# A change to a kernel

A Trainium2 kernel in raw Bass. Each change is traced through the code before it is run; then its result is given, and at the end why.

## The inputs

From the reference program:

~~~python
kernel_name = 'mk_sandwich_d1_jaxref_r8_f3b1ac'
~~~

The reference program's inputs, by name, type and shape:

~~~text
L0_attn_hidden_states: float32 [2, 512, 512]
L0_attn_in_proj_w: float32 [10304, 512]
L0_attn_conv_weight: float32 [6144, 4]
L0_attn_conv_bias: float32 [6144]
L0_attn_dt_bias: float32 [64]
L0_attn_A_log: float32 [64]
L0_attn_D: float32 [64]
L0_attn_norm_weight: float32 [4096]
L0_attn_out_proj_w: float32 [512, 4096]
L0_ffn_gate_q: int32 [1792, 512]
L0_ffn_gate_s: float32 [1792, 4]
L0_ffn_up_q: int32 [1792, 512]
L0_ffn_up_s: float32 [1792, 4]
L0_ffn_down_q: int32 [512, 1792]
L0_ffn_down_s: float32 [512, 14]
~~~

## The kernel

This version passes the check below. Parts that the changes do not touch are left out, as marked.

~~~python
from contextlib import ExitStack
import concourse.bass as bass
from concourse import mybir
F32 = mybir.dt.float32
F32R = mybir.dt.float32r
I32 = mybir.dt.int32
ALU = mybir.AluOpType
ACT = mybir.ActivationFunctionType
P = 128
DM = 512
NB, L = 2, 512
T = NB * L
NH, HD, NS = 64, 64, 128
NG = 8
HG = NH // NG
Q = 128
NC = L // Q
NT = T // Q
KT = DM // P
GW = HG * HD
CT = GW // P
NTILE = 2 + 2 * CT
NCONV = 2 + CT
TAPS = 4
NPAR = NCONV * (TAPS + 1) + 2 * CT
PD, PNW = NCONV * (TAPS + 1), NCONV * (TAPS + 1) + CT
FI = 1792
FT = FI // P
# ... lines 29 to 36 stand in the diff
    with ExitStack() as ctx:
        def sem(name):
            return ctx.enter_context(nc.semaphore(name))
        def sb(name, shape, dt, scope=ctx):
# ... lines 41 to 43 left out
        oacc = sb("oacc", [P, NT, DM], F32)
# ... lines 45 to 49 left out
        mhalf = sb("mhalf", [P, 1], F32)
        ident, tri, mask4, ones = (con[:, i, :] for i in range(4))
# ... lines 52 to 54 left out
        wo_hi = sb("wo_hi", [P, CT, DM], F32R, mix)
        wo_lo = sb("wo_lo", [P, CT, DM], F32R, mix)
        w_raw = sb("w_raw", [P, 2, KT * P], F32, mix)
        wo_raw = sb("wo_raw", [P, 2, DM], F32, mix)
        xc = sb("xc", [P, NB, NCONV, L], F32, mix)
        gate = sb("gate", [P, NB, CT, L], F32, mix)
        acc = sb("acc", [P, 2, L], F32, mix)
        th = sb("th", [P, L], F32, mix)
        cumb = sb("cumb", [P, 2, HG, Q], F32, mix)
        ecum = sb("ecum", [P, 2, CT, Q], F32, mix)
        em = sb("em", [P, HG, Q], F32, mix)
        smask = sb("smask", [P, Q], F32, mix)
        btok = sb("btok", [P, NS], F32, mix)
        xdt = sb("xdt", [P, HG, HD], F32, mix)
        xw = sb("xw", [P, HG, HD], F32, mix)
        ybuf = sb("ybuf", [P, CT, Q], F32, mix)
        ysq = sb("ysq", [P, CT * Q], F32, mix)
        zbuf = sb("zbuf", [P, CT, Q], F32, mix)
        z_hi = sb("z_hi", [P, CT, Q], F32R, mix)
        z_lo = sb("z_lo", [P, CT, Q], F32R, mix)
        hst = sb("hst", [P, HG, HD], F32, mix)
        hdec = sb("hdec", [P, HG, HD], F32, mix)
        tab = sb("tab", [P, NU, 4, NC, HG], F32, mix)
        cur = sb("cur", [P, NB, 4, NC, HG], F32, mix)
        par = sb("par", [P, NG, NPAR], F32, mix)
        cpar = sb("cpar", [P, NB, NPAR], F32, mix)
        hp = sb("hp", [NH, 4], F32, mix)
        rms = sb("rms", [P, 2], F32, mix)
# ... lines 83 to 87 left out
        f_s = sb("f_s", [P, 2 * DM], F32, ffn)
        f_hi = sb("f_hi", [P, 2, 2 * DM], F32R, ffn)
        f_lo = sb("f_lo", [P, 2, 2 * DM], F32R, ffn)
        f_th = sb("f_th", [P, 2 * NB, L], F32, ffn)
        xin = sb("xin", [P, 2, DM], F32, ffn)
# ... lines 93 to 99 stand in the diff
        s_ecum = [sem(f"s_ecum{i}") for i in range(2)]
        s_scr = sem("s_scr")
        stats, aggr, var_eps, rstd = (sem(n) for n in ("stats", "aggr", "var_eps", "rstd"))
        const_set = sem("const_set")
        normed, xtp, xt_hi_done, xt_lo_done = (sem(n) for n in ("normed", "xtp", "xt_hi_done", "xt_lo_done"))
        wdt_split, dt_mm, pre_pe, pre_act, pre_dve = (
            sem(n) for n in ("wdt_split", "dt_mm", "pre_pe", "pre_act", "pre_dve"))
        ip_done, tap0, taps, th_done, xc_done = (sem(n) for n in ("ip_done", "tap0", "taps", "th_done", "xc_done"))
        tap_step, pre_step = sem("tap_step"), sem("pre_step")
        w_hi_done, w_lo_done, wo_hi_done, wo_lo_done = (
            sem(n) for n in ("w_hi_done", "w_lo_done", "wo_hi_done", "wo_lo_done"))
        cpar_done, cur_done = sem("cpar_done"), sem("cur_done")
        st_done, xt_done, yd_done, yo_done, dh_done, ssq_done, op_done = (
            sem(n) for n in ("st_done", "xt_done", "yd_done", "yo_done", "dh_done", "ssq_done", "op_done"))
        diff_done, e_done, sq_done, z_hi_done = sem("diff_done"), sem("e_done"), sem("sq_done"), sem("z_hi_done")
        sm_done, bt_done, xdt_done, m_done, yl_done, t1_done, y_done, h_done, z_lo_done = (
            sem(n) for n in ("sm_done", "bt_done", "xdt_done", "m_done", "yl_done", "t1_done", "y_done",
                             "h_done", "z_lo_done"))
        ms_done, oacc_done = sem("ms_done"), sem("oacc_done")
        dx_done, xw_done, hd_done, z_done, ysum_half, ysum, r_done = (
            sem(n) for n in ("dx_done", "xw_done", "hd_done", "z_done", "ysum_half", "ysum", "r_done"))
# ... lines 121 to 127 left out
        def wait(eng, s, n):
            if not isinstance(n, int) or n > 0:
                eng.wait_ge(s, n)
        def groups(eng, body):
            body(0)
            with eng.Fori(1, NG - 1) as g:
                body(g)
            body(NG - 1)
        def pairs(eng, body):
            body(0)
# ... lines 138 to 143 stand in the diff
            for b in range(NB):
                for c in range(NC):
                    more = not (b == NB - 1 and last_group(g))
                    yield b, c, g * NB + b, (g * NB + b) * NC + c, more, (g + b), 1 - b
        def cumb_loads(u, c):
            return u * (NC // 2) + c // 2 + 1
        def ecum_loads(u, c):
            return u + 1 if c == 2 else u * 2 + (c + 1) // 2
        def wait_y(eng, u, q, c):
            if c == 0:
# ... lines 154 to 169 stand in the diff
            sp.dma_start(par[:], parg).then_inc(s_par, 16)
            def load_w(g, n):
                wait(sp, w_hi_done, g * NTILE + n - 1)
                wait(sp, w_lo_done, g * NTILE + n - 1)
                sp.dma_start(w_raw[:, n % 2, :], win[g, :, n, :]).then_inc(s_raw[n % 2], 16)
# ... lines 175 to 178 left out
            def load_chunk(g, b, c, u, q):
                t = b * NC + c
                wait(sp, e_done, q - 1)
                sp.dma_start(cumb[:, c % 2, :, :].rearrange("p h i -> p (h i)"),
                             cum_dram[g, t, :].unsqueeze(0).broadcast_to([P, HG * Q])).then_inc(s_cumb[c % 2], 16)
                if c > 0:
                    wait(sp, y_done, u * (NC - 1) + (0, 0, -1, 1)[c])
                    for par_ in range(2):
                        sp.dma_start(ecum[par_ * HD:(par_ + 1) * HD, c % 2, :, :].rearrange("p h i -> p (h i)"),
                                     ecum_dram[g, t, par_, :].unsqueeze(0).broadcast_to([HD, CT * Q])
                                     ).then_inc(s_ecum[c % 2], 16)
            for n in range(NTILE):
                load_w(0, n)
            for k in range(2):
                load_wo(0, k)
# ... lines 194 to 210 stand in the diff
                            load_wo(g, k)
                    if not last_group(g):
                        for n in range(NTILE):
                            if SPLIT_AT[n] == st + 1:
# ... lines 215 to 237 left out
        def _(pe):
# ... lines 239 to 251 left out
            for b in range(NB):
                s = slice(b * L, (b + 1) * L)
                for k in range(KT):
                    last = split_product(bank[2 + b][:], z_hi[:, k, :], z_lo[:, k, :], xT_hi[:, k, s], xT_lo[:, k, s],
                                         k == 0, k == KT - 1)
                last.then_inc(dt_mm, 1)
            def project(g, b, n, u):
                k0 = u * NTILE + n
                wait(pe, w_hi_done, g * NTILE + n + 1)
                wait(pe, w_lo_done, g * NTILE + n + 1)
                if n < 2:
                    wait(pe, xc_done, k0 - 1)
                elif n - 2 < NCONV:
                    wait(pe, taps, u * NCONV + n - 1)
                else:
                    wait(pe, xc_done, k0 - 1)
                s = slice(b * L, (b + 1) * L)
                for k in range(KT):
# ... lines 270 to 296 stand in the diff
                pe.wait_ge(wo_lo_done, (g + 1) * CT)
                wait(pe, oacc_done, q)
                for k in range(CT):
# ... lines 300 to 322 stand in the diff
                    for h in range(HG):
                        last = nc.tensor.matmul(B_YD[(h % 2) * HD:(h % 2 + 1) * HD, (h // 2) * Q:(h // 2 + 1) * Q],
                                                xdt[:, h, :], em[:, h, :], start=True, stop=True)
                    last.then_inc(yd_done, 1)
                    nd = u * (NC - 1) + c
                    if c > 0:
                        pe.wait_ge(h_done, nd)
                        wait(pe, t1_done, nd - 1)
# ... lines 331 to 337 stand in the diff
                        pe.wait_ge(bt_done, q + 1)
# ... lines 339 to 347 stand in the diff
                wait(pe, xt_lo_done, NT + t - 1)
                for k in range(KT):
                    last = nc.tensor.transpose(bank[t % 2][:, k * P:(k + 1) * P], xin[:, t % 2, k * P:(k + 1) * P],
                                               ident)
                last.then_inc(x2tp, 1)
# ... lines 353 to 382 left out
        def _(act):
            act.wait_ge(s_wdt, 16)
            nc.scalar.activation(z_hi[:], em[:, 0:KT, :], ACT.Copy).then_inc(wdt_split, 1)
            def split_w(g, n):
                act.wait_ge(s_raw[n % 2], (g * (NTILE // 2) + n // 2 + 1) * 16)
                wait(act, ip_done, ((g - 1) * NB + 1) * NTILE + n + 1)
                nc.scalar.activation(w_hi[:, n, :, :].rearrange("p k c -> p (k c)"), w_raw[:, n % 2, :], ACT.Copy
                                     ).then_inc(w_hi_done, 1)
            for t in range(NT):
                act.wait_ge(xtp, t + 1)
                nc.scalar.activation(xT_hi[:, :, t * P:(t + 1) * P], bank[t % 2][:].rearrange("p (k i) -> p k i", k=KT),
                                     ACT.Copy).then_inc(xt_hi_done, 1)
            for n in range(2):
# ... lines 396 to 416 stand in the diff
                if n < NCONV:
                    act.wait_ge(cpar_done, u + 1)
                    wait(act, xc_done, k0 - 1 if n > 1 else (u - 1) * NTILE + NCONV)
                    p0 = n * (TAPS + 1)
                    nc.scalar.activation(acc[:, n % 2, :], bank[n % 2][:], ACT.Identity,
                                         scale=cpar[:, b, p0 + TAPS - 1:p0 + TAPS], bias=cpar[:, b, p0 + TAPS:p0 + TAPS + 1]
# ... lines 423 to 426 left out
            def second_pass(n, u):
                k0 = u * NTILE + n
                act.wait_ge(taps, u * NCONV + n + 1)
                wait(act, xc_done, k0)
                nc.scalar.activation(th[:], acc[:, n % 2, :], ACT.Tanh, scale=0.5).then_inc(th_done, 1)
            def slot(tiles, b, u):
                for n in tiles:
# ... lines 434 to 454 stand in the diff
                        wait(act, op_done, q)
                        for k in range(CT):
# ... lines 457 to 473 stand in the diff
                nc.scalar.activation(xT_hi[:, :, t * P:(t + 1) * P], bank[t % 2][:].rearrange("p (k i) -> p k i", k=KT),
                                     ACT.Copy).then_inc(xt_hi_done, 1)
            def split_f(k, slot_, w):
                act.wait_ge(f_w, k + 1)
                if isinstance(k, int) and k > FT + 1:
# ... lines 479 to 499 left out
        def _(pool):
# ... lines 501 to 505 left out
            def split_w(g, n):
                pool.wait_ge(w_hi_done, g * NTILE + n + 1)
                nc.gpsimd.tensor_tensor(w_lo[:, n, :, :].rearrange("p k c -> p (k c)"), w_raw[:, n % 2, :],
                                        w_hi[:, n, :, :].rearrange("p k c -> p (k c)").bitcast(F32), ALU.subtract
                                        ).then_inc(w_lo_done, 1)
            for t in range(NT):
                power(t)
            pool.wait_ge(wdt_split, 1)
            nc.gpsimd.tensor_tensor(z_lo[:], em[:, 0:KT, :], z_hi[:].bitcast(F32), ALU.subtract).then_inc(wdt_split, 1)
            for n in range(NTILE):
# ... lines 516 to 562 stand in the diff
                pool.wait_ge(f_hi_done, k + 1)
                nc.gpsimd.tensor_tensor(f_lo[:, slot_, 0:w], f_s[:, 0:w], f_hi[:, slot_, 0:w].bitcast(F32), ALU.subtract
                                        ).then_inc(f_lo_done, 1)
            with pool.Fori(0, FT // 2) as j:
# ... lines 567 to 573 left out
        def _(dve):
            def moments(k, src):
                nc.vector.bn_stats(ln_st[:, k, :], src).then_inc(stats, 1)
                dve.wait_ge(stats, k + 1)
                nc.vector.bn_aggr(ln_mv[:, k, :], ln_st[:, k, :]).then_inc(aggr, 1)
                dve.wait_ge(aggr, k + 1)
                nc.vector.tensor_scalar(ln_ve[:, k:k + 1], ln_mv[:, k, 1:2], EPS, None, ALU.add).then_inc(var_eps, 1)
# ... lines 581 to 591 stand in the diff
                    dve.wait_ge(dx_done, q0)
                    dve.wait_ge(e_done, q0)
                    dve.wait_ge(xw_done, (u - 1) * (NC - 1))
# ... lines 595 to 601 stand in the diff
                dve.wait_ge(xt_hi_done, t + 1)
# ... lines 603 to 667 stand in the diff
                    dve.wait_ge(tap0, u * NCONV + n + 1)
                    dve.wait_ge(cpar_done, u + 1)
                    p0 = n * (TAPS + 1)
                    for d in range(1, TAPS):
                        last = nc.vector.scalar_tensor_tensor(
# ... lines 673 to 684 left out
            def second_use(n, b, u):
# ... lines 686 to 689 left out
                nc.vector.scalar_tensor_tensor(out=xc[:, b, n, :], in0=th[:], scalar=1.0, in1=acc[:, n % 2, :],
                                               op0=ALU.add, op1=ALU.mult).then_inc(xc_done, 1)
            def slot(tiles, b, u):
                for n in tiles:
# ... lines 694 to 700 stand in the diff
                nc.vector.tensor_scalar(rms[:, 0:1], B_S[:, 2 * Q:2 * Q + 1], 1.0 / GW, EPS, ALU.mult, ALU.add
                                        ).then_inc(ms_done, 1)
            def gather_out(g, t, q):
                dve.wait_ge(op_done, q + 1)
                dve.wait_ge(r_done, q + 1)
                if isinstance(g, int) and g == 0:
                    nc.vector.tensor_scalar(oacc[:, t, :], B_OP[:], rms[:, 1:2], None, ALU.mult).then_inc(oacc_done, 1)
# ... lines 708 to 750 stand in the diff
                        nc.vector.tensor_tensor(ecum[:, c % 2, :, :], B_YO[:].rearrange("p (k i) -> p k i", k=CT),
                                                ecum[:, c % 2, :, :], ALU.mult).then_inc(t1_done, 1)
                        dve.wait_ge(yl_done, q + 1)
                        dve.wait_ge(t1_done, nd)
                        nc.vector.tensor_tensor(ybuf[:], ybuf[:], ecum[:, c % 2, :, :], ALU.add).then_inc(y_done, 1)
                    if c < NC - 1:
                        dve.wait_ge(dh_done, nd + 1)
                        hflat = hst[:].rearrange("p h d -> p (h d)")
                        if c == 0:
                            wait(dve, yo_done, u * (NC - 1))
                            nc.vector.tensor_copy(hflat, B_DH[:]).then_inc(h_done, 1)
                        else:
# ... lines 763 to 771 stand in the diff
            for t in range(NT):
                dve.wait_ge(oacc_done, NU * NC)
                k = NT + 2 * t
                moments(k, oacc[:, t, :])
# ... lines 776 to 880 left out
~~~

## The check

Each version is built for the chip and then run in the instruction-level simulator with its race detector on. The run must end, and the outputs must be finite and agree with the reference within bounds. A version can fail by a data race, a semaphore race, a deadlock, NaN or inf, wrong values, a read of memory that it has not written, or a refusal by the build. The simulator fills memory that was never written with NaN and refuses most reads of bytes that still belong to an earlier tile.

## Change 1, to the kernel above

~~~diff
--- before.py
+++ after.py
@@ -29,8 +29,8 @@
 EPS = 1e-5
 NU = NB * NG
 DT, WE, CUM, DEC = range(4)
-SLOTS = [([], [0], [1]), ([2], [3], [4]), ([], [5], [6]), ([7], [8], [9])]
-SPLIT_AT = [2, 2, 3, 3, 3, 4, 4, 5, 5, 5]
+SLOTS = [([0], [1]), ([2], [3, 4]), ([5], [6, 7]), ([8], [9])]
+SPLIT_AT = [2, 2, 3, 3, 3, 4, 4, 4, 5, 5]
 def mixer_and_ffn(nc, x, win, wdt, wo, parg, hpar, consts, gu_q, gu_s, dn_q, dn_s, out):
     cum_dram = nc.dram_tensor("cum_dram", [NG, NT, HG * Q], F32, kind="Internal").ap()
     ecum_dram = nc.dram_tensor("ecum_dram", [NG, NT, 2, CT * Q], F32, kind="Internal").ap()
@@ -93,7 +93,8 @@
         ffn.close()
         bank = [ctx.enter_context(nc.psum_tensor(f"bank{i}", [P, DM], F32)) for i in range(8)]
         B_OP, B_DH, B_XT, B_S, B_YD, B_YO = bank[2:8]
-        s_x, s_con, s_par, s_hp, s_wdt = (sem(n) for n in ("s_x", "s_con", "s_par", "s_hp", "s_wdt"))
+        s_x = [sem(f"s_x{t}") for t in range(NT)]
+        s_con, s_par, s_hp, s_wdt = (sem(n) for n in ("s_con", "s_par", "s_hp", "s_wdt"))
         s_raw = [sem(f"s_raw{i}") for i in range(2)]
         s_woraw = [sem(f"s_woraw{i}") for i in range(2)]
         s_cumb = [sem(f"s_cumb{i}") for i in range(2)]
@@ -138,6 +139,8 @@
             with eng.Fori(1, FT // 2 - 1) as j:
                 body(j)
             body(FT // 2 - 1)
+        def following(b, c, u, more):
+            return (b, c + 1, u) if c < NC - 1 else (1 - b, 0, u + 1) if more else None
         def last_group(g):
             return isinstance(g, int) and g == NG - 1
         def steps(g):
@@ -154,16 +157,18 @@
                 eng.wait_ge(yl_done, q + 1)
             else:
                 eng.wait_ge(y_done, u * (NC - 1) + c)
-        xcf = xc[:].rearrange("p b n l -> p (b n l)")
-        gf = gate[:].rearrange("p b n l -> p (b n l)")
-        dt_raw, dt_abs, dt_e1, dt_ln, dt_h, a_h = (xcf[0:NH, k * T:(k + 1) * T] for k in range(6))
-        cum_h, ecum_h = xcf[0:NH, 0:T], xcf[0:NH, T:2 * T]
-        a_tok, cum_tok, diff_tok, w_tok = (gf[:, k * DM:(k + 1) * DM] for k in range(4))
+        cumf = cumb[:].rearrange("p s h i -> p (s h i)")
+        dt_raw, dt_abs = cumf[0:NH, 0:T], cumf[0:NH, T:2 * T]
+        dt_e1 = ecum[:].rearrange("p s k i -> p (s k i)")[0:NH, :]
+        dt_ln = em[:].rearrange("p h i -> p (h i)")[0:NH, :]
+        dt_h, a_h, cum_h, ecum_h = dt_e1, dt_abs, dt_raw, dt_ln
+        a_tok, cum_tok = (v[:].rearrange("p h d -> p (h d)") for v in (xdt, xw))
+        diff_tok, w_tok = ysq[:], zbuf[:].rearrange("p k i -> p (k i)")
         block = ctx.enter_context(nc.Block())
         @block.sync
         def _(sp):
             for t in range(NT):
-                sp.dma_start(oacc[:, t, :], x[t * P:(t + 1) * P, :]).then_inc(s_x, 16)
+                sp.dma_start(oacc[:, t, :], x[t * P:(t + 1) * P, :]).then_inc(s_x[t], 16)
             sp.dma_start(con[:], consts).then_inc(s_con, 16)
             sp.dma_start(em[:, 0:KT, :], wdt).then_inc(s_wdt, 16)
             sp.dma_start(hp[:, 0:2], hpar).then_inc(s_hp, 16)
@@ -194,17 +199,20 @@
             sp.wait_ge(pre_dve, 15)
             for g in range(NG):
                 sp.dma_start(cum_dram[g].rearrange("t (h i) -> h t i", h=HG),
-                             xcf[g * HG:(g + 1) * HG, 0:T].rearrange("h (t i) -> h t i", t=NT)).then_inc(s_scr, 16)
+                             cum_h[g * HG:(g + 1) * HG, :].rearrange("h (t i) -> h t i", t=NT)).then_inc(s_scr, 16)
                 for hh in range(2):
                     sp.dma_start(ecum_dram[g, :, hh, :].rearrange("t (h i) -> h t i", h=CT),
-                                 xcf[g * HG + hh:(g + 1) * HG:2, T:2 * T].rearrange("h (t i) -> h t i", t=NT)
+                                 ecum_h[g * HG + hh:(g + 1) * HG:2, :].rearrange("h (t i) -> h t i", t=NT)
                                  ).then_inc(s_scr, 16)
             sp.wait_ge(s_scr, 16 * 3 * NG)
             load_chunk(0, 0, 0, 0, 0)
+            load_chunk(0, 0, 1, 0, 1)
             def body(g):
                 for b, c, u, q, more, gn, bn in steps(g):
-                    if c < NC - 1 or more:
-                        load_chunk(*((g, b, c + 1, u) if c < NC - 1 else (gn, bn, 0, u + 1)), q + 1)
+                    if c < NC - 2:
+                        load_chunk(g, b, c + 2, u, q + 2)
+                    elif more:
+                        load_chunk(gn, bn, c + 2 - NC, u + 1, q + 2)
                     st = b * NC + c
                     if st == 0:
                         for k in range(2, CT):
@@ -270,27 +278,33 @@
                     last = split_product(bank[n % 2][:], w_hi[:, n, k, :], w_lo[:, n, k, :],
                                          xT_hi[:, k, s], xT_lo[:, k, s], k == 0, k == KT - 1)
                 last.then_inc(ip_done, 1)
+            for n in range(2):
+                project(0, 0, n, 0)
             pe.wait_ge(pre_dve, 6)
             for src, o in ((dt_h, bank[4]), (a_h, bank[5])):
                 for t in range(NT):
                     last = nc.tensor.transpose(o[:, t * NH:(t + 1) * NH], src[:, t * P:(t + 1) * P], ident[0:NH, 0:NH])
                 last.then_inc(pre_pe, 1)
+            project(0, 0, 2, 0)
             pe.wait_ge(pre_dve, 8)
             nc.tensor.matmul(bank[6][:], tri, a_tok, start=True, stop=True).then_inc(pre_pe, 1)
             nc.tensor.matmul(bank[7][:], ones, a_tok, start=True, stop=True).then_inc(pre_pe, 1)
+            project(0, 0, 3, 0)
             pe.wait_ge(pre_dve, 9)
             for t in range(NT):
                 last = nc.tensor.transpose(bank[4 + t // 4][0:NH, (t % 4) * P:(t % 4 + 1) * P],
                                            cum_tok[:, t * NH:(t + 1) * NH], ident)
             last.then_inc(pre_pe, 1)
-            for n in range(NTILE):
+            for n in range(4, NTILE):
                 project(0, 0, n, 0)
-            def out_project(g, q):
+            def sum_squares(q):
                 pe.wait_ge(ysum, q + 1)
-                pe.wait_ge(sm_done, q + 1)
-                pe.wait_ge(bt_done, q + 1)
+                now = q + 1 if isinstance(q, int) and q == NU * NC - 1 else q + 2
+                pe.wait_ge(sm_done, now)
+                pe.wait_ge(bt_done, now)
                 nc.tensor.matmul(B_S[:, 2 * Q:2 * Q + 1], ysq[:, 0:Q], ones[:, 0:1], start=True, stop=True
                                  ).then_inc(ssq_done, 1)
+            def out_project(g, q):
                 pe.wait_ge(z_hi_done, q + 1)
                 pe.wait_ge(z_lo_done, q + 1)
                 pe.wait_ge(wo_hi_done, (g + 1) * CT)
@@ -300,23 +314,22 @@
                     last = split_product(B_OP[:], z_hi[:, k, :], z_lo[:, k, :], wo_hi[:, k, :], wo_lo[:, k, :],
                                          k == 0, k == CT - 1)
                 last.then_inc(op_done, 1)
+            def by_token(b, c, u, q):
+                s = slice(c * Q, (c + 1) * Q)
+                pe.wait_ge(xc_done, u * NTILE + NCONV)
+                wait(pe, ms_done, q - 1)
+                nc.tensor.matmul(B_S[:, 0:Q], xc[:, b, 0, s], xc[:, b, 1, s], start=True, stop=True)
+                nc.tensor.transpose(B_S[:, Q:2 * Q], xc[:, b, 0, s], ident).then_inc(st_done, 1)
+                wait(pe, xdt_done, q)
+                for k in range(CT):
+                    last = nc.tensor.transpose(B_XT[:, k * P:(k + 1) * P], xc[:, b, 2 + k, s], ident)
+                last.then_inc(xt_done, 1)
+            by_token(0, 0, 0, 0)
             def body(g):
                 for b, c, u, q, more, gn, bn in steps(g):
-                    if not (isinstance(q, int) and q == 0):
-                        out_project(g if b or c else g - 1, q - 1)
-                    for n in SLOTS[c][0] if more else []:
-                        project(gn, bn, n, u + 1)
-                    s = slice(c * Q, (c + 1) * Q)
-                    pe.wait_ge(xc_done, u * NTILE + NCONV)
-                    wait(pe, ms_done, q)
-                    nc.tensor.matmul(B_S[:, 0:Q], xc[:, b, 0, s], xc[:, b, 1, s], start=True, stop=True)
-                    nc.tensor.transpose(B_S[:, Q:2 * Q], xc[:, b, 0, s], ident).then_inc(st_done, 1)
-                    wait(pe, xdt_done, q)
-                    for k in range(CT):
-                        last = nc.tensor.transpose(B_XT[:, k * P:(k + 1) * P], xc[:, b, 2 + k, s], ident)
-                    last.then_inc(xt_done, 1)
-                    for n in SLOTS[c][1] if more else []:
-                        project(gn, bn, n, u + 1)
+                    first = isinstance(q, int) and q == 0
+                    if not first:
+                        sum_squares(q - 1)
                     pe.wait_ge(m_done, q + 1)
                     pe.wait_ge(xdt_done, q + 1)
                     wait(pe, yl_done, q)
@@ -331,7 +344,7 @@
                         for k in range(CT):
                             last = nc.tensor.matmul(B_YO[:, k * Q:(k + 1) * Q],
                                                     hst[:, 2 * k:2 * k + 2, :].rearrange("p h d -> p (h d)"),
-                                                    xc[:, b, 1, s], start=True, stop=True)
+                                                    xc[:, b, 1, c * Q:(c + 1) * Q], start=True, stop=True)
                         last.then_inc(yo_done, 1)
                     if c < NC - 1:
                         pe.wait_ge(xw_done, nd + 1)
@@ -339,9 +352,16 @@
                         wait(pe, h_done, nd)
                         nc.tensor.matmul(B_DH[:], btok[:], xw[:].rearrange("p h d -> p (h d)"),
                                          start=True, stop=True).then_inc(dh_done, 1)
-                    for n in SLOTS[c][2] if more else []:
+                    if nxt := following(b, c, u, more):
+                        by_token(*nxt, q + 1)
+                    for n in SLOTS[c][0] if more else []:
+                        project(gn, bn, n, u + 1)
+                    if not first:
+                        out_project(g if b or c else g - 1, q - 1)
+                    for n in SLOTS[c][1] if more else []:
                         project(gn, bn, n, u + 1)
             groups(pe, body)
+            sum_squares(NU * NC - 1)
             out_project(NG - 1, NU * NC - 1)
             for t in range(NT):
                 pe.wait_ge(x2n_done, t + 1)
@@ -396,21 +416,13 @@
                 split_w(0, n)
             act.wait_ge(s_hp, 16)
             nc.scalar.activation(hp[:, 2:3], hp[:, 1:2], ACT.Exp).then_inc(pre_act, 1)
+            act.wait_ge(wdt_split, 2)
             act.wait_ge(pre_dve, 2)
             nc.scalar.activation(dt_abs, dt_abs, ACT.Exp, scale=-1.0).then_inc(pre_act, 1)
             act.wait_ge(pre_dve, 3)
             nc.scalar.activation(dt_ln, dt_e1, ACT.Ln).then_inc(pre_act, 1)
             for n in range(2, NTILE):
                 split_w(0, n)
-            act.wait_ge(pre_pe, 4)
-            act.wait_ge(pre_dve, 10)
-            nc.scalar.activation(w_tok, diff_tok, ACT.Exp).then_inc(pre_act, 1)
-            for b in range(NB):
-                o = tab[:, b::NB, DEC, :, :].rearrange("p g c h -> p c g h")
-                i_ = bank[7][:, b * (DM // 2):(b + 1) * (DM // 2)].rearrange("p (c g h) -> p c g h", c=NC, h=HG)
-                nc.scalar.activation(o, i_, ACT.Exp).then_inc(pre_act, 1)
-            act.wait_ge(pre_dve, 13)
-            nc.scalar.activation(ecum_h, cum_h, ACT.Exp).then_inc(pre_act, 1)
             def first_pass(n, b, u):
                 k0 = u * NTILE + n
                 act.wait_ge(ip_done, k0 + 1)
@@ -434,21 +446,46 @@
                     if 0 < n <= NCONV:
                         second_pass(n - 1, u)
                     first_pass(n, b, u)
-            slot(range(NTILE), 0, 0)
+            slot(range(4), 0, 0)
+            act.wait_ge(pre_pe, 4)
+            act.wait_ge(pre_dve, 10)
+            nc.scalar.activation(w_tok, diff_tok, ACT.Exp).then_inc(pre_act, 1)
+            for b in range(NB):
+                o = tab[:, b::NB, DEC, :, :].rearrange("p g c h -> p c g h")
+                i_ = bank[7][:, b * (DM // 2):(b + 1) * (DM // 2)].rearrange("p (c g h) -> p c g h", c=NC, h=HG)
+                nc.scalar.activation(o, i_, ACT.Exp).then_inc(pre_act, 1)
+            slot([4], 0, 0)
+            act.wait_ge(pre_dve, 13)
+            nc.scalar.activation(ecum_h, cum_h, ACT.Exp).then_inc(pre_act, 1)
+            slot(range(5, NTILE), 0, 0)
+            def decays(b, c, u, q):
+                act.wait_ge(s_cumb[c % 2], cumb_loads(u, c) * 16)
+                act.wait_ge(cur_done, u + 1)
+                wait(act, yd_done, q)
+                for h in range(HG):
+                    last = nc.scalar.activation(em[:, h, :], cumb[:, c % 2, h, :], ACT.Relu, scale=-1.0,
+                                                bias=cur[:, b, CUM, c, h:h + 1])
+                last.then_inc(diff_done, 1)
+                act.wait_ge(diff_done, q + 1)
+                nc.scalar.activation(em[:], em[:], ACT.Exp, scale=-1.0).then_inc(e_done, 1)
             act.wait_ge(wdt_split, 2)
             act.wait_ge(dt_mm, NB)
+            decays(0, 0, 0, 0)
             def body(g):
                 for b, c, u, q, more, gn, bn in steps(g):
+                    if nxt := following(b, c, u, more):
+                        decays(*nxt, q + 1)
                     slot(SLOTS[c][0] if more else [], bn, u + 1)
-                    act.wait_ge(s_cumb[c % 2], cumb_loads(u, c) * 16)
-                    act.wait_ge(cur_done, u + 1)
-                    wait(act, yd_done, q)
-                    for h in range(HG):
-                        last = nc.scalar.activation(em[:, h, :], cumb[:, c % 2, h, :], ACT.Relu, scale=-1.0,
-                                                    bias=cur[:, b, CUM, c, h:h + 1])
-                    last.then_inc(diff_done, 1)
-                    act.wait_ge(diff_done, q + 1)
-                    nc.scalar.activation(em[:], em[:], ACT.Exp, scale=-1.0).then_inc(e_done, 1)
+                    wait_y(act, u, q, c)
+                    wait(act, ssq_done, q)
+                    nc.scalar.activation(ysq[:], ybuf[:].rearrange("p k i -> p (k i)"), ACT.Square).then_inc(sq_done, 1)
+                    if not last_group(g):
+                        for n in range(NTILE):
+                            if SPLIT_AT[n] == b * NC + c:
+                                split_w(g + 1, n)
+                    act.wait_ge(z_done, q + 1)
+                    wait(act, op_done, q)
+                    nc.scalar.activation(z_hi[:], zbuf[:], ACT.Copy).then_inc(z_hi_done, 1)
                     slot(SLOTS[c][1] if more else [], bn, u + 1)
                     if b == 0 and c == 0:
                         act.wait_ge(cpar_done, u + 1)
@@ -457,17 +494,6 @@
                             act.wait_ge(s_woraw[k % 2], (g * (CT // 2) + k // 2 + 1) * 16)
                             nc.scalar.activation(wo_hi[:, k, :], wo_raw[:, k % 2, :], ACT.Copy,
                                                  scale=cpar[:, b, PNW + k:PNW + k + 1]).then_inc(wo_hi_done, 1)
-                    if not last_group(g):
-                        for n in range(NTILE):
-                            if SPLIT_AT[n] == b * NC + c:
-                                split_w(g + 1, n)
-                    wait_y(act, u, q, c)
-                    wait(act, ssq_done, q)
-                    nc.scalar.activation(ysq[:], ybuf[:].rearrange("p k i -> p (k i)"), ACT.Square).then_inc(sq_done, 1)
-                    slot(SLOTS[c][2] if more else [], bn, u + 1)
-                    act.wait_ge(z_done, q + 1)
-                    wait(act, op_done, q)
-                    nc.scalar.activation(z_hi[:], zbuf[:], ACT.Copy).then_inc(z_hi_done, 1)
             groups(act, body)
             for t in range(NT):
                 act.wait_ge(x2tp, t + 1)
@@ -516,47 +542,56 @@
                 split_w(0, n)
             def over(table, b, c):
                 return cur[:, b, table, c, :].unsqueeze(2).broadcast_to([P, HG, HD])
+            def skip_term(b, c, u, q):
+                pool.wait_ge(xc_done, u * NTILE + NCONV)
+                pool.wait_ge(cpar_done, u + 1)
+                wait(pool, sq_done, q)
+                wait(pool, z_done, q)
+                nc.gpsimd.tensor_tensor(ybuf[:], xc[:, b, 2:2 + CT, c * Q:(c + 1) * Q],
+                                        cpar[:, b, PD:PD + CT].unsqueeze(2).broadcast_to([P, CT, Q]), ALU.mult
+                                        ).then_inc(dx_done, 1)
+            def state_terms(b, c, u, q):
+                nd = u * (NC - 1) + c
+                pool.wait_ge(cur_done, u + 1)
+                if c < NC - 1:
+                    pool.wait_ge(xdt_done, q + 1)
+                    wait(pool, dh_done, nd)
+                    nc.gpsimd.tensor_tensor(xw[:], xdt[:], over(WE, b, c), ALU.mult).then_inc(xw_done, 1)
+                    if c > 0:
+                        pool.wait_ge(h_done, nd)
+                        nc.gpsimd.tensor_tensor(hdec[:], hst[:], over(DEC, b, c), ALU.mult).then_inc(hd_done, 1)
+            def root(q):
+                pool.wait_ge(ms_done, q + 1)
+                wait(pool, oacc_done, q)
+                nc.gpsimd.tensor_tensor(rms[:, 1:2], rms[:, 0:1], mhalf[:], ALU.pow).then_inc(r_done, 1)
+            state_terms(0, 0, 0, 0)
+            skip_term(0, 0, 0, 0)
             def body(g):
                 for b, c, u, q, more, gn, bn in steps(g):
-                    first = isinstance(q, int) and q == 0
-                    nd = u * (NC - 1) + c
-                    if not first:
-                        pool.wait_ge(ms_done, q)
-                        wait(pool, oacc_done, q - 1)
-                        nc.gpsimd.tensor_tensor(rms[:, 1:2], rms[:, 0:1], mhalf[:], ALU.pow).then_inc(r_done, 1)
-                    pool.wait_ge(xc_done, u * NTILE + NCONV)
-                    pool.wait_ge(cpar_done, u + 1)
-                    wait(pool, sq_done, q)
-                    wait(pool, z_done, q)
-                    nc.gpsimd.tensor_tensor(ybuf[:], xc[:, b, 2:2 + CT, c * Q:(c + 1) * Q],
-                                            cpar[:, b, PD:PD + CT].unsqueeze(2).broadcast_to([P, CT, Q]), ALU.mult
-                                            ).then_inc(dx_done, 1)
-                    if c < NC - 1:
-                        pool.wait_ge(xdt_done, q + 1)
-                        wait(pool, dh_done, nd)
-                        nc.gpsimd.tensor_tensor(xw[:], xdt[:], over(WE, b, c), ALU.mult).then_inc(xw_done, 1)
-                        if c > 0:
-                            pool.wait_ge(h_done, nd)
-                            nc.gpsimd.tensor_tensor(hdec[:], hst[:], over(DEC, b, c), ALU.mult).then_inc(hd_done, 1)
-                    if not last_group(g):
-                        for n in range(NTILE):
-                            if SPLIT_AT[n] == b * NC + c:
-                                split_w(g + 1, n)
+                    if not (isinstance(q, int) and q == 0):
+                        root(q - 1)
                     wait_y(pool, u, q, c)
                     pool.wait_ge(xc_done, (u + 1) * NTILE)
                     wait(pool, z_hi_done, q)
                     wait(pool, z_lo_done, q)
                     nc.gpsimd.tensor_tensor(zbuf[:], ybuf[:], gate[:, b, :, c * Q:(c + 1) * Q], ALU.mult
                                             ).then_inc(z_done, 1)
+                    nxt = following(b, c, u, more)
+                    if nxt:
+                        state_terms(*nxt, q + 1)
                     pool.wait_ge(sq_done, q + 1)
                     nc.gpsimd.tensor_tensor(ysq[:, 0:2 * Q], ysq[:, 0:2 * Q], ysq[:, 2 * Q:4 * Q], ALU.add
                                             ).then_inc(ysum_half, 1)
                     pool.wait_ge(ysum_half, q + 1)
                     nc.gpsimd.tensor_tensor(ysq[:, 0:Q], ysq[:, 0:Q], ysq[:, Q:2 * Q], ALU.add).then_inc(ysum, 1)
+                    if nxt:
+                        skip_term(*nxt, q + 1)
+                    if not last_group(g):
+                        for n in range(NTILE):
+                            if SPLIT_AT[n] == b * NC + c:
+                                split_w(g + 1, n)
             groups(pool, body)
-            pool.wait_ge(ms_done, NU * NC)
-            pool.wait_ge(oacc_done, NU * NC - 1)
-            nc.gpsimd.tensor_tensor(rms[:, 1:2], rms[:, 0:1], mhalf[:], ALU.pow).then_inc(r_done, 1)
+            root(NU * NC - 1)
             for k in range(2 * NT):
                 power(NT + k)
             def split_f(k, slot_, w):
@@ -581,11 +616,12 @@
             def normalize(k, dst, src):
                 dve.wait_ge(rstd, k + 1)
                 return nc.vector.tensor_scalar(dst, src, ln_mv[:, k, 0:1], ln_rs[:, k:k + 1], ALU.subtract, ALU.mult)
-            dve.wait_ge(s_x, 16 * NT)
-            for t in range(NT):
-                moments(t, oacc[:, t, :])
-            for t in range(NT):
-                normalize(t, oacc[:, t, :], oacc[:, t, :]).then_inc(normed, 1)
+            for t in range(NT + 1):
+                if t < NT:
+                    dve.wait_ge(s_x[t], 16)
+                    moments(t, oacc[:, t, :])
+                if t > 0:
+                    normalize(t - 1, oacc[:, t - 1, :], oacc[:, t - 1, :]).then_inc(normed, 1)
             def copy_params(g, b, u):
                 if not (isinstance(u, int) and u < 2):
                     q0 = (u - 1) * NC
@@ -595,7 +631,8 @@
                     dve.wait_ge(hd_done, (u - 1) * (NC - 2))
                     if b == 0:
                         dve.wait_ge(wo_hi_done, g * CT)
-                nc.vector.tensor_copy(cpar[:, b, :], par[:, g, :]).then_inc(cpar_done, 1)
+                if not (isinstance(u, int) and u == 0):
+                    nc.vector.tensor_copy(cpar[:, b, :], par[:, g, :]).then_inc(cpar_done, 1)
                 nc.vector.tensor_copy(cur[:, b, :, :, :].rearrange("p k c h -> p (k c h)"),
                                       tab[:, u, :, :, :].rearrange("p k c h -> p (k c h)")).then_inc(cur_done, 1)
             for t in range(NT):
@@ -603,65 +640,6 @@
                 sl = slice(t * P, (t + 1) * P)
                 nc.vector.tensor_tensor(xT_lo[:, :, sl], bank[t % 2][:].rearrange("p (k i) -> p k i", k=KT),
                                         xT_hi[:, :, sl].bitcast(F32), ALU.subtract).then_inc(xt_lo_done, 1)
-            dve.wait_ge(s_par, 16)
-            nc.vector.tensor_scalar(par[:, :, PD:PD + 2 * CT], par[:, :, PD:PD + 2 * CT], 0.5, None, ALU.mult
-                                    ).then_inc(pre_dve, 1)
-            dve.wait_ge(s_hp, 16)
-            dve.wait_ge(dt_mm, NB)
-            for b in range(NB):
-                last = nc.vector.tensor_scalar(dt_raw[:, b * L:(b + 1) * L], bank[2 + b][0:NH, :], hp[:, 0:1], None, ALU.add)
-            last.then_inc(pre_step, 1)
-            dve.wait_ge(pre_step, 1)
-            nc.vector.scalar_tensor_tensor(out=dt_abs, in0=dt_raw, scalar=-1.0, in1=dt_raw, op0=ALU.mult, op1=ALU.max
-                                           ).then_inc(pre_dve, 1)
-            dve.wait_ge(pre_act, 2)
-            nc.vector.tensor_scalar(dt_e1, dt_abs, 1.0, None, ALU.add).then_inc(pre_dve, 1)
-            dve.wait_ge(pre_dve, 3)
-            nc.vector.scalar_tensor_tensor(out=a_h, in0=dt_e1, scalar=-1.0, in1=dt_abs, op0=ALU.add, op1=ALU.subtract
-                                           ).then_inc(pre_step, 1)
-            dve.wait_ge(pre_step, 2)
-            dve.wait_ge(pre_act, 3)
-            nc.vector.tensor_tensor(dt_ln, dt_ln, a_h, ALU.subtract).then_inc(pre_step, 1)
-            nc.vector.tensor_scalar(hp[:, 3:4], hp[:, 2:3], -1.0, None, ALU.mult).then_inc(pre_dve, 1)
-            dve.wait_ge(pre_step, 3)
-            dve.wait_ge(pre_dve, 4)
-            nc.vector.scalar_tensor_tensor(out=dt_h, in0=dt_raw, scalar=0.0, in1=dt_ln, op0=ALU.max, op1=ALU.add
-                                           ).then_inc(pre_dve, 1)
-            dve.wait_ge(pre_dve, 5)
-            nc.vector.tensor_scalar(a_h, dt_h, hp[:, 3:4], None, ALU.mult).then_inc(pre_dve, 1)
-            def by_unit(table, b):
-                return tab[:, b::NB, table, :, :].rearrange("p g c h -> p c g h")
-            def by_token(flat, b):
-                return flat[:, b * (DM // 2):(b + 1) * (DM // 2)].rearrange("p (c g h) -> p c g h", c=NC, h=HG)
-            dve.wait_ge(pre_pe, 1)
-            for b in range(NB):
-                last = nc.vector.tensor_scalar(by_unit(DT, b), by_token(bank[4][:], b), 0.5, None, ALU.mult)
-            last.then_inc(pre_dve, 1)
-            dve.wait_ge(pre_pe, 2)
-            nc.vector.tensor_copy(a_tok, bank[5][:]).then_inc(pre_dve, 1)
-            dve.wait_ge(pre_pe, 3)
-            nc.vector.tensor_copy(cum_tok, bank[6][:]).then_inc(pre_dve, 1)
-            dve.wait_ge(pre_pe, 4)
-            dve.wait_ge(pre_dve, 9)
-            nc.vector.tensor_tensor(diff_tok, bank[7][:], cum_tok, ALU.subtract).then_inc(pre_dve, 1)
-            for b in range(NB):
-                last = nc.vector.tensor_copy(by_unit(CUM, b), by_token(cum_tok, b))
-            last.then_inc(pre_dve, 1)
-            dve.wait_ge(pre_pe, 5)
-            for k in range(2):
-                nc.vector.tensor_copy(cum_h[:, k * 4 * P:(k + 1) * 4 * P], bank[4 + k][0:NH, :]).then_inc(pre_dve, 1)
-            dve.wait_ge(pre_act, 4)
-            for b in range(NB):
-                last = nc.vector.tensor_scalar(by_unit(WE, b), by_token(w_tok, b), 0.5, None, ALU.mult)
-            last.then_inc(pre_dve, 1)
-            dve.wait_ge(pre_act, 7)
-            nc.vector.tensor_scalar(ecum_h, ecum_h, 0.5, None, ALU.mult).then_inc(pre_dve, 1)
-            dve.wait_ge(pre_act, 6)
-            dve.wait_ge(pre_dve, 15)
-            copy_params(0, 0, 0)
-            dve.wait_ge(s_scr, 16 * 3 * NG)
-            nc.vector.memset(oacc[:, NT - 1, :], 0.0).then_inc(pre_step, 1)
-            dve.wait_ge(pre_step, 4)
             def first_use(n, b, u):
                 k0 = u * NTILE + n
                 if n < NCONV:
@@ -694,7 +672,70 @@
                     if 0 < n <= NCONV:
                         second_use(n - 1, b, u)
                     first_use(n, b, u)
-            slot(range(NTILE), 0, 0)
+            dve.wait_ge(s_par, 16)
+            nc.vector.tensor_scalar(par[:, :, PD:PD + 2 * CT], par[:, :, PD:PD + 2 * CT], 0.5, None, ALU.mult
+                                    ).then_inc(pre_dve, 1)
+            dve.wait_ge(pre_dve, 1)
+            nc.vector.tensor_copy(cpar[:, 0, :], par[:, 0, :]).then_inc(cpar_done, 1)
+            dve.wait_ge(s_hp, 16)
+            dve.wait_ge(dt_mm, NB)
+            for b in range(NB):
+                last = nc.vector.tensor_scalar(dt_raw[:, b * L:(b + 1) * L], bank[2 + b][0:NH, :], hp[:, 0:1], None, ALU.add)
+            last.then_inc(pre_step, 1)
+            dve.wait_ge(pre_step, 1)
+            nc.vector.scalar_tensor_tensor(out=dt_abs, in0=dt_raw, scalar=-1.0, in1=dt_raw, op0=ALU.mult, op1=ALU.max
+                                           ).then_inc(pre_dve, 1)
+            dve.wait_ge(pre_act, 2)
+            nc.vector.tensor_scalar(dt_e1, dt_abs, 1.0, None, ALU.add).then_inc(pre_dve, 1)
+            dve.wait_ge(pre_dve, 3)
+            nc.vector.scalar_tensor_tensor(out=dt_abs, in0=dt_e1, scalar=-1.0, in1=dt_abs, op0=ALU.add, op1=ALU.subtract
+                                           ).then_inc(pre_step, 1)
+            dve.wait_ge(pre_step, 2)
+            dve.wait_ge(pre_act, 3)
+            nc.vector.tensor_tensor(dt_ln, dt_ln, dt_abs, ALU.subtract).then_inc(pre_step, 1)
+            nc.vector.tensor_scalar(hp[:, 3:4], hp[:, 2:3], -1.0, None, ALU.mult).then_inc(pre_dve, 1)
+            dve.wait_ge(pre_step, 3)
+            dve.wait_ge(pre_dve, 4)
+            nc.vector.scalar_tensor_tensor(out=dt_h, in0=dt_raw, scalar=0.0, in1=dt_ln, op0=ALU.max, op1=ALU.add
+                                           ).then_inc(pre_dve, 1)
+            dve.wait_ge(pre_dve, 5)
+            nc.vector.tensor_scalar(a_h, dt_h, hp[:, 3:4], None, ALU.mult).then_inc(pre_dve, 1)
+            def by_unit(table, b):
+                return tab[:, b::NB, table, :, :].rearrange("p g c h -> p c g h")
+            def by_token(flat, b):
+                return flat[:, b * (DM // 2):(b + 1) * (DM // 2)].rearrange("p (c g h) -> p c g h", c=NC, h=HG)
+            slot([0], 0, 0)
+            dve.wait_ge(pre_pe, 1)
+            for b in range(NB):
+                last = nc.vector.tensor_scalar(by_unit(DT, b), by_token(bank[4][:], b), 0.5, None, ALU.mult)
+            last.then_inc(pre_dve, 1)
+            dve.wait_ge(pre_pe, 2)
+            nc.vector.tensor_copy(a_tok, bank[5][:]).then_inc(pre_dve, 1)
+            slot([1], 0, 0)
+            dve.wait_ge(pre_pe, 3)
+            nc.vector.tensor_copy(cum_tok, bank[6][:]).then_inc(pre_dve, 1)
+            dve.wait_ge(pre_pe, 4)
+            dve.wait_ge(pre_dve, 9)
+            nc.vector.tensor_tensor(diff_tok, bank[7][:], cum_tok, ALU.subtract).then_inc(pre_dve, 1)
+            for b in range(NB):
+                last = nc.vector.tensor_copy(by_unit(CUM, b), by_token(cum_tok, b))
+            last.then_inc(pre_dve, 1)
+            slot([2, 3], 0, 0)
+            dve.wait_ge(pre_pe, 5)
+            for k in range(2):
+                nc.vector.tensor_copy(cum_h[:, k * 4 * P:(k + 1) * 4 * P], bank[4 + k][0:NH, :]).then_inc(pre_dve, 1)
+            dve.wait_ge(pre_act, 4)
+            for b in range(NB):
+                last = nc.vector.tensor_scalar(by_unit(WE, b), by_token(w_tok, b), 0.5, None, ALU.mult)
+            last.then_inc(pre_dve, 1)
+            slot([4], 0, 0)
+            dve.wait_ge(pre_act, 7)
+            nc.vector.tensor_scalar(ecum_h, ecum_h, 0.5, None, ALU.mult).then_inc(pre_dve, 1)
+            dve.wait_ge(pre_dve, 15)
+            copy_params(0, 0, 0)
+            nc.vector.memset(oacc[:, NT - 1, :], 0.0).then_inc(pre_step, 1)
+            slot(range(5, NTILE), 0, 0)
+            dve.wait_ge(pre_step, 4)
             def mean_square(q):
                 dve.wait_ge(ssq_done, q + 1)
                 wait(dve, r_done, q)
@@ -708,43 +749,34 @@
                 else:
                     nc.vector.scalar_tensor_tensor(out=oacc[:, t, :], in0=B_OP[:], scalar=rms[:, 1:2], in1=oacc[:, t, :],
                                                    op0=ALU.mult, op1=ALU.add).then_inc(oacc_done, 1)
+            def matrix(b, c, u, q):
+                nd = u * (NC - 1) + c
+                dve.wait_ge(st_done, q + 1)
+                wait(dve, dh_done, nd)
+                nc.vector.tensor_tensor(smask[:], B_S[:, 0:Q], mask4, ALU.mult).then_inc(sm_done, 1)
+                nc.vector.tensor_copy(btok[:], B_S[:, Q:2 * Q]).then_inc(bt_done, 1)
+                dve.wait_ge(xt_done, q + 1)
+                wait(dve, yd_done, q)
+                wait(dve, xw_done, nd)
+                dve.wait_ge(cur_done, u + 1)
+                nc.vector.tensor_tensor(xdt[:], B_XT[:].rearrange("p (h d) -> p h d", h=HG),
+                                        cur[:, b, DT, c, :].unsqueeze(2).broadcast_to([P, HG, HD]), ALU.mult
+                                        ).then_inc(xdt_done, 1)
+                dve.wait_ge(e_done, q + 1)
+                dve.wait_ge(sm_done, q + 1)
+                nc.vector.tensor_tensor(em[:], em[:], smask[:].unsqueeze(1).broadcast_to([P, HG, Q]), ALU.mult
+                                        ).then_inc(m_done, 1)
+            matrix(0, 0, 0, 0)
             def body(g):
                 for b, c, u, q, more, gn, bn in steps(g):
+                    first = isinstance(q, int) and q == 0
                     nd = u * (NC - 1) + c
-                    if not (isinstance(q, int) and q == 0):
+                    if not first:
                         mean_square(q - 1)
-                    if c == 0 and more:
-                        copy_params(gn, bn, u + 1)
-                    slot(SLOTS[c][0] if more else [], bn, u + 1)
-                    dve.wait_ge(st_done, q + 1)
-                    wait(dve, dh_done, nd)
-                    nc.vector.tensor_tensor(smask[:], B_S[:, 0:Q], mask4, ALU.mult).then_inc(sm_done, 1)
-                    nc.vector.tensor_copy(btok[:], B_S[:, Q:2 * Q]).then_inc(bt_done, 1)
-                    dve.wait_ge(xt_done, q + 1)
-                    wait(dve, yd_done, q)
-                    wait(dve, xw_done, nd)
-                    dve.wait_ge(cur_done, u + 1)
-                    nc.vector.tensor_tensor(xdt[:], B_XT[:].rearrange("p (h d) -> p h d", h=HG),
-                                            cur[:, b, DT, c, :].unsqueeze(2).broadcast_to([P, HG, HD]), ALU.mult
-                                            ).then_inc(xdt_done, 1)
-                    dve.wait_ge(e_done, q + 1)
-                    dve.wait_ge(sm_done, q + 1)
-                    nc.vector.tensor_tensor(em[:], em[:], smask[:].unsqueeze(1).broadcast_to([P, HG, Q]), ALU.mult
-                                            ).then_inc(m_done, 1)
-                    if not (isinstance(q, int) and q == 0):
-                        gather_out(g if b or c else g - 1, (b * NC + c - 1) % NT, q - 1)
-                    slot(SLOTS[c][1] if more else [], bn, u + 1)
-                    if b == 0 and c == 0:
-                        for k in range(CT):
-                            dve.wait_ge(wo_hi_done, g * CT + k + 1)
-                            nc.vector.scalar_tensor_tensor(out=wo_lo[:, k, :], in0=wo_raw[:, k % 2, :],
-                                                           scalar=cpar[:, b, PNW + k:PNW + k + 1],
-                                                           in1=wo_hi[:, k, :].bitcast(F32), op0=ALU.mult,
-                                                           op1=ALU.subtract).then_inc(wo_lo_done, 1)
                     dve.wait_ge(yd_done, q + 1)
                     dve.wait_ge(dx_done, q + 1)
                     nc.vector.tensor_tensor(ybuf[:], B_YD[:].rearrange("p (k i) -> p k i", k=CT), ybuf[:], ALU.add
-                                                 ).then_inc(yl_done, 1)
+                                            ).then_inc(yl_done, 1)
                     if c > 0:
                         dve.wait_ge(yo_done, nd)
                         dve.wait_ge(s_ecum[c % 2], ecum_loads(u, c) * 32)
@@ -763,9 +795,23 @@
                             dve.wait_ge(hd_done, u * (NC - 2) + c)
                             nc.vector.tensor_tensor(hflat, B_DH[:], hdec[:].rearrange("p h d -> p (h d)"), ALU.add
                                                     ).then_inc(h_done, 1)
-                    slot(SLOTS[c][2] if more else [], bn, u + 1)
+                    if nxt := following(b, c, u, more):
+                        matrix(*nxt, q + 1)
+                    if c == 0 and more:
+                        copy_params(gn, bn, u + 1)
+                    slot(SLOTS[c][0] if more else [], bn, u + 1)
+                    if not first:
+                        gather_out(g if b or c else g - 1, (b * NC + c - 1) % NT, q - 1)
                     dve.wait_ge(z_hi_done, q + 1)
                     nc.vector.tensor_tensor(z_lo[:], zbuf[:], z_hi[:].bitcast(F32), ALU.subtract).then_inc(z_lo_done, 1)
+                    slot(SLOTS[c][1] if more else [], bn, u + 1)
+                    if b == 0 and c == 0:
+                        for k in range(CT):
+                            dve.wait_ge(wo_hi_done, g * CT + k + 1)
+                            nc.vector.scalar_tensor_tensor(out=wo_lo[:, k, :], in0=wo_raw[:, k % 2, :],
+                                                           scalar=cpar[:, b, PNW + k:PNW + k + 1],
+                                                           in1=wo_hi[:, k, :].bitcast(F32), op0=ALU.mult,
+                                                           op1=ALU.subtract).then_inc(wo_lo_done, 1)
             groups(dve, body)
             mean_square(NU * NC - 1)
             gather_out(NG - 1, NT - 1, NU * NC - 1)
~~~

### Trace

1. Diff in order, no judgement:
 - `SLOTS` two lists per step; `SPLIT_AT[7]` 5→4.
 - `s_x` becomes one semaphore per tile; `following` added.
 - Scratch views move from `xc`/`gate` to `cumb`, `ecum`, `em`, `xdt`, `xw`, `ysq`, `zbuf`.
 - SP: dumps use `cum_h`, `ecum_h`; chunk loads run two ahead.
 - PE: first projections interleaved with the preamble; `sum_squares` split from `out_project`; `by_token` one chunk early.
 - ACT: preamble interleaved with `slot`; `decays` early; splits before `z_hi`.
 - Pool: `skip_term`, `state_terms`, `root` reordered; splits last.
 - DVE: interleaved norm, early `cpar`, preamble with slots, `matrix` early.

2. Views. `cumb` holds 2·8·128 = 2048 columns, so two views of T = 1024 fit; `ecum` 2·4·128 = 1024; `em` 8·128 = 1024; `xdt`, `xw`, `ysq`, `zbuf` 512 each, equal to DM. All begin at partition 0, so two-input DVE operands share a quadrant.

3. Does `dt_ln` overwrite `wdt`, which sits in `em[:, 0:KT, :]`? Its readers are the ACT copy and the Pool subtract, each incrementing `wdt_split`. The new `act.wait_ge(wdt_split, 2)` stands before the Ln.

4. Aliases in the softplus chain. `dt_abs` is rewritten in place after `pre_dve` 3 and `pre_act` 2, and `dt_ln` subtracts it after `pre_step` 2 and `pre_act` 3. `dt_h` replaces `dt_e1`, whose readers are Ln (`pre_act` 3) and the DVE step (`pre_step` 2). `a_h` replaces `dt_abs` after `pre_dve` 5, which follows `pre_step` 3. `cum_h` replaces `dt_raw`, last read for `dt_h`. `ecum_h` replaces `dt_ln` after `pre_dve` 13. Each reader is behind a wait.

5. Counts. `pre_dve`: par 1, abs 2, e1 3, hp 4, dt_h 5, a_h 6, DT 7, a_tok 8, cum_tok 9, diff 10, CUM 11, cum_h 12–13, WE 14, ecum 15. `pre_act`: 1, 2, 3, w_tok 4, DEC 5–6, ecum 7. `pre_step`: 1, 2, 3, memset 4. The removed `pre_act` 6 wait is implied by 7, since ScalarE is strict FIFO and its earlier increments are also needed to reach 7.

6. The removed `dve.wait_ge(s_scr, ...)` protected `xc`. Does anything now overwrite the dump sources in flight? `decays(0)` writes `em`, but waits `s_cumb[0]` ≥ 16, a load SP issues only after `s_scr` ≥ 16·3·8. Between them the two `load_chunk` calls overwrite `cumb` and `ecum` behind that same wait; `a_h` and `dt_h` were read by PE before `pre_pe` 2, upstream of `pre_dve` 15. Closed.

7. Preamble cycle? PE `project(2)` needs `taps` 1, from DVE `slot([0])`, which needs ACT `first_pass(0)` and `ip_done` 1, already projected. `project(3)` needs `taps` 2, from `slot([1])`, after a_tok from `pre_pe` 2. DVE then waits `pre_pe` 3 and 4, issued before `project(3)`. `slot([2, 3])` needs `tap0` 4 from ACT `slot(range(4))`, before ACT's `pre_pe` 4 wait. `pre_pe` 5 follows `pre_dve` 9. ACT `slot([4])` needs `taps` 4 and `ip_done` 5, with `project(4)` needing `taps` 3. DVE reaches all of them in order; no cycle.

8. Early `cpar`: copied after `pre_dve` 1, incrementing `cpar_done` to 1; `copy_params(0, 0, 0)` skips only that copy. Counts stay u + 1. At u = 1 and u = 2 the copy runs; from 2 on its `dx_done`, `e_done`, `xw_done`, `hd_done` waits name only unit u−2's chunks.

9. Loads. Chunk q+2 waits `e_done` ≥ q+1, meaning chunk q of the same parity is consumed. `ecum`: c = 2 waits 3u−1, c = 1 waits 3u, c = 3 waits 3u+1, each the previous user of its half. Step c = 3 issues next-unit c = 1 and waits 3(u+1), delivered in that same DVE step from earlier loads. One load at a time is outstanding per `s_cumb` parity and one pair per `s_ecum` parity.

10. B_S (bank 5). `sum_squares(q-1)` waits `sm_done`, `bt_done` ≥ q+1, so chunk q was read by DVE first. `by_token(q+1)` waits `ms_done` ≥ q, so the mean of q−1 was read. The last call uses q+1 = 64, as no chunk follows. Each group is a single start/stop matmul, so bit clearing harms nothing.

11. Early matrix. `em` for q+1 waits `yd_done` q+1; `xdt` waits that and `xw_done`; `btok` waits `dh_done`; `smask` is read by the previous DVE multiply, ahead of `yd_done`, whose wait inside `matrix` comes after the `smask` write in program order. Correction: PE `by_token(q+1)` follows YD(q), which waited `m_done` q+1; hence `st_done` q+2 already implies that multiply finished.

12. `ybuf`: `skip_term(q+1)` waits `sq_done` and `z_done` q+1, both readers. `xw` waits `dh_done` nd; `hdec` waits `h_done` nd, and DVE's `hst` update waits `hd_done`. `ysq` square waits `ssq_done` q.

13. Middle-step deadlock? ACT splits now precede `z_hi`. At st 4 tiles 5, 6, 7 split: load 7 needs `w_hi` and `w_lo` of 5; `w_lo` comes at Pool's end of st 4. Before it Pool needs `sq_done` (ACT, ahead of the splits), `xdt_done` q+2 (DVE `matrix`, ahead of `z_lo`) and older `z_hi`. SP is held in st 3, but already issued the chunk of st 5, all that ACT's decays at st 4 need. Tile 7 of unit 2g+1 was projected at st 2. St 3 with tiles 2, 3, 4 behaves alike; no cycle.

14. Output. ACT `z_hi(q)` waits `op_done` q, from `out_project(q-1)` in the same PE step, after `project` of slot 0. At c = 1, `project(4)` needs tile 2's taps, done in slot 0. Overwriting `wo_hi` at st 0 follows that `op_done` wait, so group g−1's weights are spent. `by_token` of the next unit needs `xc_done` +6: tile 5's second pass runs with tile 6 at c = 2, one step early enough.

15. Early `project(0)` reuses bank 0 after the x transposes; the exact waits before `dt_mm` are left out. Those products consume all of `xT_hi` and `xT_lo`, whose writers read these banks. Hidden FFN handoff lines cannot be judged.

16. Weighing: no fault found. The riskiest new access is `decays(0)` writing `em` over `ecum_h` while DMA may read it; `act.wait_ge(s_cumb[c % 2], cumb_loads(u, c) * 16)`, behind SP's `s_scr` wait, closes it. Residual risk is a missed cycle or an unseen line; the forecast is a pass.

Verdict before the run: it passes the check (chance of passing: 85 in 100).

### Result

The version passed the check.

## Why change 1 passed

A near version deadlocked:

~~~text
DeadlockException: Deadlock detected!
simulate(): machine quiescent with 7 timeline(s) still parked — deadlock:
  Core 0: ACT waits for SP, SP waits for ACT.
  The program has branches, so an instruction said to be still to come may never run.
  Core 0: ACT is stuck at I-3894 (EventSemaphore, just before kernel.py:463): s_cumb0 (Sem116) is 32 and must be >= 48. SP I-153 (DMACopy, kernel.py:187) would add 16, but comes 2 instructions after I-150, where SP is stuck; 9 more instructions would add to it.
[cut]
~~~

From that version to this one:

~~~diff
--- before.py
+++ after.py
@@ -207,8 +207,11 @@
             sp.wait_ge(s_scr, 16 * 3 * NG)
             load_chunk(0, 0, 0, 0, 0)
+            load_chunk(0, 0, 1, 0, 1)
             def body(g):
                 for b, c, u, q, more, gn, bn in steps(g):
-                    if c < NC - 1 or more:
-                        load_chunk(*((g, b, c + 1, u) if c < NC - 1 else (gn, bn, 0, u + 1)), q + 1)
+                    if c < NC - 2:
+                        load_chunk(g, b, c + 2, u, q + 2)
+                    elif more:
+                        load_chunk(gn, bn, c + 2 - NC, u + 1, q + 2)
                     st = b * NC + c
                     if st == 0:
~~~

The riskiest place is SP's refill of group weights, which can block ahead of chunk loads that ACT needs. At st 2 SP loads tiles 2, 3 and 4 of group g+1. Tile 4 reuses the `w_raw` half of tile 2 and waits `w_hi_done` for it. ACT splits tile 2 only in st 3 (`SPLIT_AT[2]` is 3), after `decays(*nxt, q + 1)` for the next chunk.

In the near version st 2 loads only chunk 3. Chunk 4's load stands in st 3, behind the blocked weight load. ACT's decays for chunk 4 need `cumb_loads(1, 0)` = 3 loads, so 48. Chunks 0 and 2 give 32, as the message says, and SP and ACT wait on each other. The message does not name SP's wait; the `w_hi_done` wait is likely, since the `e_done` 3 of chunk 4's load would already be met.

Here `load_chunk(gn, bn, c + 2 - NC, u + 1, q + 2)` issues chunk 4 at st 2, before the weight loads. It waits `e_done` ≥ 3, which ACT reaches in step 1. SP held at st 3 by tile 7 has likewise already issued chunk 5. The rule comes from code and message: a queue blocked on a consumer must first have issued what that consumer waits for from it ahead of the release.

On a chip. No chip run of this version is shown, and a pass in the simulator leaves that open.

The trace in hindsight. The forecast was right. Step 13 decided it: SP "already issued the chunk of st 5", and "St 3 with tiles 2, 3, 4 behaves alike" covers the place where the near version stopped. Step 9 gives the matching `e_done` ≥ q+1. Step 15 rested on left-out lines about banks 0 and 1 and the FFN; the pass settles them for the simulator only. Step 16 named the `em` overwrite as riskiest, while the near version broke at the load distance that step 13 had closed.

To carry over. When a consumer is moved one chunk earlier, check on the loading queue whether any blocking wait for that consumer's later work now stands ahead of the load it needs, using the first group's semaphore counts.
